# Edge ranks from per-partition bucket counts: rewritten part planning and per-tile rank bookkeeping in the first edge pass

A Trainium2 kernel in raw Bass, reviewed for correctness before it was run.

## The reference

~~~python
import numpy as np
import jax
import jax.numpy as jnp
def _softmax(x, axis=-1):
    return jax.nn.softmax(x, axis=axis)
def _gelu(x):
    return jax.nn.gelu(x, approximate=True)
def _silu(x):
    return jax.nn.silu(x)
def _sigmoid(x):
    return jax.nn.sigmoid(x)
def _layernorm(x, axis=-1, eps=1e-05):
    m = jnp.mean(x, axis=axis, keepdims=True)
    v = jnp.var(x, axis=axis, keepdims=True)
    return (x - m) / jnp.sqrt(v + eps)
def _scatter_add(tgt, idx, src, axis=0):
    return tgt.at[idx].add(src)
def _segment_sum(src, seg, n):
    return jax.ops.segment_sum(src, seg, n)
kernel_name = 'mk_gnn_resnorm_d2_gnn_r8_94182f'
def setup_inputs(seed: int=0):
    np.random.seed(seed)
    _w = jnp.asarray
    def _rec_inputs():
        import jax
        import jax.numpy as jnp
        _gk = jax.random.key(seed)
        x = -0.0003713 + 1 * jax.random.normal(jax.random.fold_in(_gk, 1), (12500, 128), jnp.float32)
        _s = jax.random.randint(jax.random.fold_in(_gk, 2), (200000,), 0, 12500, jnp.int32)
        _d = jax.random.randint(jax.random.fold_in(_gk, 3), (200000,), 0, 12500, jnp.int32)
        _loop = jnp.arange(12500, dtype=jnp.int32)
        src = jnp.concatenate([_s, _d, _loop])
        dst = jnp.concatenate([_d, _s, _loop])
        _o = jnp.argsort(dst, stable=True)
        src = src[_o]
        dst = dst[_o]
        edge_attr_50 = 0.000154925 + 1.00009 * jax.random.normal(jax.random.fold_in(_gk, 11), (412500, 50), jnp.float32)
        edge_weight = jax.random.uniform(jax.random.fold_in(_gk, 13), (412500,), jnp.float32, 0.0, 0.999998)
        return (x, src, dst, edge_attr_50, edge_weight)
    x, src, dst, edge_attr_50, edge_weight = _rec_inputs()
    def _L0_gnn_setup():
        import jax, jax.numpy as jnp
        import numpy as np
        EPS = 0.0
        key = jax.random.key(seed)
        kx, ke, kw, k1, k2 = jax.random.split(key, 5)
        N, E, D, H = (12500, 75000, 128, 128)
        x = jax.random.normal(kx, (N, D), dtype=jnp.float32)
        edge_index = jax.random.randint(ke, (2, E), 0, N, dtype=jnp.int64)
        edge_weight = jax.random.uniform(kw, (E,), dtype=jnp.float32)
        W1 = jax.random.normal(k1, (D, H), dtype=jnp.float32) * (1.0 / np.sqrt(D))
        b1 = jnp.zeros((H,), dtype=jnp.float32)
        W2 = jax.random.normal(k2, (H, D), dtype=jnp.float32) * (1.0 / np.sqrt(H))
        b2 = jnp.zeros((D,), dtype=jnp.float32)
        return {'x': x, 'edge_index': edge_index, 'edge_weight': edge_weight, 'W1': W1, 'b1': b1, 'W2': W2, 'b2': b2}
    _L0_gnn_all = _L0_gnn_setup()
    _L0_gnn_in = {k: v for k, v in _L0_gnn_all.items() if k in ('W1', 'b1', 'W2', 'b2')}
    del _L0_gnn_all
    def _L1_gnn_setup():
        import jax, jax.numpy as jnp
        import numpy as np
        CUTOFF = 10.0
        LOG2 = float(np.log(2.0))
        N_NODES = 6250
        N_EDGES = 100000
        IN_CH = 128
        FILTERS = 128
        OUT_CH = 128
        N_GAUSS = 50
        def _xavier(key, shape):
            fan_in, fan_out = (shape[1], shape[0])
            bound = float(np.sqrt(6.0 / (fan_in + fan_out)))
            return jax.random.uniform(key, shape, jnp.float32, -bound, bound)
        key = jax.random.key(seed)
        ks = jax.random.split(key, 10)
        h = jax.random.normal(ks[0], (N_NODES, IN_CH), jnp.float32)
        edge_index = jax.random.randint(ks[1], (2, N_EDGES), 0, N_NODES, jnp.int32)
        edge_weight = jax.random.uniform(ks[2], (N_EDGES,), jnp.float32) * CUTOFF
        edge_attr = jax.random.normal(ks[3], (N_EDGES, N_GAUSS), jnp.float32)
        return {'h': h, 'edge_index': edge_index, 'edge_weight': edge_weight, 'edge_attr': edge_attr, 'lin1_w': _xavier(ks[4], (FILTERS, IN_CH)), 'nn_w1': _xavier(ks[5], (FILTERS, N_GAUSS)), 'nn_b1': jnp.zeros((FILTERS,), jnp.float32), 'nn_w2': _xavier(ks[6], (FILTERS, FILTERS)), 'nn_b2': jnp.zeros((FILTERS,), jnp.float32), 'lin2_w': _xavier(ks[7], (OUT_CH, FILTERS)), 'lin2_b': jnp.zeros((OUT_CH,), jnp.float32)}
    _L1_gnn_all = _L1_gnn_setup()
    _L1_gnn_in = {k: v for k, v in _L1_gnn_all.items() if k in ('lin1_w', 'nn_w1', 'nn_b1', 'nn_w2', 'nn_b2', 'lin2_w', 'lin2_b')}
    del _L1_gnn_all
    return {'x': x, 'src': src, 'dst': dst, 'edge_attr_50': edge_attr_50, 'edge_weight': edge_weight, 'L0_gnn_W1': _L0_gnn_in['W1'], 'L0_gnn_b1': _L0_gnn_in['b1'], 'L0_gnn_W2': _L0_gnn_in['W2'], 'L0_gnn_b2': _L0_gnn_in['b2'], 'L1_gnn_lin1_w': _L1_gnn_in['lin1_w'], 'L1_gnn_nn_w1': _L1_gnn_in['nn_w1'], 'L1_gnn_nn_b1': _L1_gnn_in['nn_b1'], 'L1_gnn_nn_w2': _L1_gnn_in['nn_w2'], 'L1_gnn_nn_b2': _L1_gnn_in['nn_b2'], 'L1_gnn_lin2_w': _L1_gnn_in['lin2_w'], 'L1_gnn_lin2_b': _L1_gnn_in['lin2_b']}
def reference(x, src, dst, edge_attr_50, edge_weight, L0_gnn_W1, L0_gnn_b1, L0_gnn_W2, L0_gnn_b2, L1_gnn_lin1_w, L1_gnn_nn_w1, L1_gnn_nn_b1, L1_gnn_nn_w2, L1_gnn_nn_b2, L1_gnn_lin2_w, L1_gnn_lin2_b):
    import jax
    import jax.numpy as jnp
    def _L0_gnn_ref(x, edge_index, edge_weight, W1, b1, W2, b2):
        import jax, jax.numpy as jnp
        import numpy as np
        EPS = 0.0
        N = x.shape[0]
        src, dst = (edge_index[0], edge_index[1])
        msg = edge_weight[:, None] * x[src]
        agg = jax.ops.segment_sum(msg, dst, num_segments=N)
        out = (1.0 + EPS) * x + agg
        h = jax.nn.relu(out @ W1 + b1)
        return h @ W2 + b2
    def _L1_gnn_ref(h, edge_index, edge_weight, edge_attr, lin1_w, nn_w1, nn_b1, nn_w2, nn_b2, lin2_w, lin2_b):
        import jax, jax.numpy as jnp
        import numpy as np
        CUTOFF = 10.0
        LOG2 = float(np.log(2.0))
        N_NODES = 6250
        N_EDGES = 100000
        IN_CH = 128
        FILTERS = 128
        OUT_CH = 128
        N_GAUSS = 50
        def _xavier(key, shape):
            fan_in, fan_out = (shape[1], shape[0])
            bound = float(np.sqrt(6.0 / (fan_in + fan_out)))
            return jax.random.uniform(key, shape, jnp.float32, -bound, bound)
        n_nodes = h.shape[0]
        h1 = h @ lin1_w.T
        c = 0.5 * (jnp.cos(edge_weight * jnp.pi / CUTOFF) + 1.0)
        x = jax.nn.softplus(edge_attr @ nn_w1.T + nn_b1) - LOG2
        W = (jax.nn.softplus(x @ nn_w2.T + nn_b2) - LOG2) * c[:, None]
        msg = W * h1[edge_index[1]]
        agg = jax.ops.segment_sum(msg, edge_index[0], num_segments=n_nodes)
        h2 = h1 + agg
        return h2 @ lin2_w.T + lin2_b
    edge_index = jnp.stack([src, dst])
    x = _layernorm(x + _L0_gnn_ref(x, edge_index, edge_weight, L0_gnn_W1, L0_gnn_b1, L0_gnn_W2, L0_gnn_b2), axis=-1)
    x = _layernorm(x + _L1_gnn_ref(x, edge_index, edge_weight, edge_attr_50, L1_gnn_lin1_w, L1_gnn_nn_w1, L1_gnn_nn_b1, L1_gnn_nn_w2, L1_gnn_nn_b2, L1_gnn_lin2_w, L1_gnn_lin2_b), axis=-1)
    return x
_drawn_inputs = setup_inputs
def setup_inputs(seed=0):
    import zlib
    import numpy as np
    out = dict(_drawn_inputs(seed))
    spreads = {'L0_gnn_b1': (0.0, 0.1),
     'L0_gnn_b2': (0.0, 0.1),
     'L1_gnn_nn_b1': (0.0, 0.1),
     'L1_gnn_nn_b2': (0.0, 0.1),
     'L1_gnn_lin2_b': (0.0, 0.1)}
    factors = {}
    for name, (base, spread) in spreads.items():
        noise = np.random.default_rng([zlib.crc32(name.encode()), seed]).standard_normal(out[name].shape)
        drawn = base * np.exp(spread * noise) if base else spread * noise
        out[name] = jnp.asarray(drawn.astype(out[name].dtype))
    for name, factor in factors.items():
        out[name] = (out[name] * factor).astype(out[name].dtype)
    return out
~~~

## The kernel before

This version passed the check below.

Parts that the change does not touch are left out, as marked.

~~~python
from contextlib import ExitStack
import concourse.bass as bass
from concourse import mybir
D = 128
P = 128
N = 12500
E = 412500
GAUSS = 50
UNIT = 512
G = UNIT // P
UNITS = -(-N // UNIT)
NPAD = UNITS * UNIT
SUB = 8
HALF = SUB // 2
HE = HALF * P
TE = SUB * P
T = -(-E // TE)
EPAD = T * TE
NGRP = -(-T // P)
WIN = 42
KEEP = 3 * WIN
MAXJOBS = T * (-(-N // WIN))
LN_EPS = 1e-5
CREDIT = 4
CUTOFF = 10.0
PI = 3.141592653589793
MAGIC = 1.5 * 2.0 ** 23
NB = NPAD // P
RW = 132
BLOCK = 512
PARTS = 4
PT = -(-T // PARTS)
PART_COLS = PT * SUB
TURN = 3
SLOTS = TURN * PT
PART_ROWS = SLOTS * BLOCK
TABLES = 2
TABLE_PARTS = PARTS // TABLES
TABLE_TILES = TABLE_PARTS * PT
TABROWS = TABLE_PARTS * PART_ROWS
BEHIND = 4
SPIN = 6
SPIN0 = 3
SUMMING = T - PT - BEHIND
PAIRS = NB + SUB
PLAN_STEPS = 9
assert SUMMING % 2 == 0 and TABLE_TILES % 2 == 0
assert PT * TE // BLOCK + NB < SLOTS and NB < PT
def edge_network_kernel(nc, x_rows, x_cols, src_cols, dst_cols, w_cols, dst_rows,
                        attr_cols, W1, b1, W2, b2, lin1T, nn1T, nn2T, nnb2, lin2T, lin2b, out):
    f32, i32, i16, bf16 = mybir.dt.float32, mybir.dt.int32, mybir.dt.int16, mybir.dt.bfloat16
    ALU = mybir.AluOpType
    ACT = mybir.ActivationFunctionType
    AX = mybir.AxisListType
    ds = bass.ds
    ctx = ExitStack()
    with ctx:
        def sb(name, shape, dt):
            return ctx.enter_context(nc.sbuf_tensor(name, shape, dt))
        def sem(name):
            return ctx.enter_context(nc.semaphore(name))
        dst16 = nc.dram_tensor("dst16", [T, TE], i16, kind="Internal").ap()
        base_d = nc.dram_tensor("base_d", [NGRP * P, 1], i32, kind="Internal").ap()
        nwin_d = nc.dram_tensor("nwin_d", [NGRP * P, 1], i32, kind="Internal").ap()
        hid_d = nc.dram_tensor("hidden", [T + 1, 2, P, HE], f32, kind="Internal").ap()
        x1_d = nc.dram_tensor("x1_d", [NPAD, D], f32, kind="Internal").ap()
        h1_parts = nc.dram_tensor("h1_parts", [NPAD, 3 * D], bf16, kind="Internal").ap()
        spare = nc.dram_tensor("spare", [32, 16], f32, kind="Internal").ap()
        sorted_d = [nc.dram_tensor(f"sorted_messages{k}", [TABROWS + TE, RW], f32, kind="Internal").ap() for k in range(TABLES)]
        srci = sb("srci", [P, T * SUB], i32)
        dstf = sb("dstf", [P, T * SUB], f32)
        wgt = sb("wgt", [P, T * SUB], f32)
        rank = sb("rank", [P, T * SUB], f32)
        meta = sb("meta", [P, T * SUB, 2], f32)
        base = sb("base", [P, T + 1], i32)
        basef = sb("basef", [P, T], f32)
        nwin = sb("nwin", [P, T + 1], i32)
        ident = sb("ident", [P, P], f32)
        lower = sb("lower", [P, P], bf16)
        ones16 = sb("ones16", [P, P], bf16)
        bucket16 = sb("bucket16", [P, T * SUB], bf16)
        counts = sb("counts", [P, P], f32)
        seen = sb("seen", [P, NB], f32)
        before_col = sb("before_col", [P, NB], f32)
        upto = sb("upto", [P, NB], f32)
        ones = sb("ones", [P, 1], f32)
        slot_rows = sb("slot_rows", [P, SLOTS], f32)
        earlier = sb("earlier", [P, SUB, SUB], f32)
# ... lines 89 to 104 left out
        bank = [ctx.enter_context(nc.psum_tensor(f"bank{i}", [P, 512], f32)) for i in range(8)]
# ... lines 106 to 109 left out
        with ExitStack() as c0:
            def sb0(name, shape, dt):
                return c0.enter_context(nc.sbuf_tensor(name, shape, dt))
# ... lines 113 to 130 left out
            COLS = T * SUB
# ... lines 132 to 136 left out
            with nc.Block() as block:
                @block.sync
                def _(sp):
# ... lines 140 to 142 left out
                    sp.wait_ge(s_win, 1)
                    sp.dma_start(base_d[:, :].rearrange("(i p) o -> p i o", p=P), least[:, :].rearrange("p (i o) -> p i o", o=1), allow_slow_non_contiguous=True).then_inc(win_st, 16)
                    sp.dma_start(nwin_d[:, :].rearrange("(i p) o -> p i o", p=P), most[:, :].rearrange("p (i o) -> p i o", o=1), allow_slow_non_contiguous=True).then_inc(win_st, 16)
                    sp.wait_ge(win_st, 32)
                    sp.dma_start(base[:, 0:T], base_d[0:T, :].rearrange("t o -> o t").broadcast_to([P, T])).then_inc(s_tab, 16)
# ... lines 148 to 179 left out
                def _(pool):
# ... lines 181 to 189 left out
                    pool.memset(ident[:, :], 0.0).then_inc(s_pool, 1)
                    pool.memset(lower[:, :], 1.0).then_inc(s_pool, 1)
                    pool.memset(ones16[:, :], 1.0).then_inc(s_pool, 1)
                    pool.memset(before_col[:, :], 1.0).then_inc(s_pool, 1)
                    pool.memset(earlier[:, :, :], 1.0).then_inc(s_pool, 1)
                    pool.memset(zero16[:, :], 0.0).then_inc(s_pool, 1)
                    pool.wait_ge(padded, 5)
                    pool.memset(ones3[0:3, :], 1.0).then_inc(s_pool, 1)
# ... lines 198 to 202 left out
                    pool.iota(cols[:, :], pattern=[[1, P]], base=0, channel_multiplier=0,
                              allow_small_or_imprecise_dtypes=True).then_inc(s_pool, 1)
                    pool.iota(slot_rows[:, :], pattern=[[BLOCK, SLOTS]], base=0, channel_multiplier=0,
                              allow_small_or_imprecise_dtypes=True).then_inc(s_pool, 1)
                    pool.iota(pidx[:, :], pattern=[[0, 1]], base=0, channel_multiplier=1,
                              allow_small_or_imprecise_dtypes=True).then_inc(s_pool, 1)
                    pool.iota(spare_rows[:, :], pattern=[[P, SUB]], base=TABROWS, channel_multiplier=1,
                              allow_small_or_imprecise_dtypes=True).then_inc(s_pool, 1)
                    pool.wait_ge(s_pool, 18)
                    pool.affine_select(out=ident[:, :], in_=ident[:, :], compare_op=ALU.not_equal, fill=1.0,
# ... lines 213 to 229 left out
                def _(dve):
# ... lines 231 to 248 left out
                    for i in range(NGRP):
                        dve.wait_ge(dst_in[i], 16)
                        dve.tensor_reduce(least[0:g[i], i:i + 1], rows_i[0:g[i], i, :], axis=AX.X, op=ALU.min).then_inc(s_dv, 1)
                        dve.tensor_reduce(most[0:g[i], i:i + 1], rows_i[0:g[i], i, :], axis=AX.X, op=ALU.max).then_inc(s_dv, 1)
                    dve.wait_ge(s_dv, 2 * NGRP)
                    dve.tensor_tensor(most[:, :], most[:, :], least[:, :], ALU.subtract).then_inc(s_dv, 1)
                    dve.wait_ge(s_dv, 2 * NGRP + 1)
                    dve.tensor_scalar(span_f[:, :], most[:, :], (WIN - 1) / 2, 1.0 / WIN, ALU.subtract, ALU.mult).then_inc(s_dv, 1)
                    dve.wait_ge(s_dv, 2 * NGRP + 2)
                    dve.tensor_single_scalar(span_f[:, :], span_f[:, :], MAGIC, ALU.add).then_inc(s_dv, 1)
                    dve.wait_ge(s_dv, 2 * NGRP + 3)
                    dve.tensor_single_scalar(most[:, :], span_f[:, :], MAGIC - 1, ALU.subtract).then_inc(s_win, 1)
# ... lines 261 to 263 left out
                    dve.wait_ge(w_in, 16)
                    dve.tensor_scalar(turned, wgt[:, :], 1.0 / (2 * CUTOFF), MAGIC, ALU.mult, ALU.add).then_inc(turns_done, 1)
                    dve.wait_ge(turns_done, 1)
                    dve.tensor_scalar(turned, turned, MAGIC, -2 * CUTOFF, ALU.subtract, ALU.mult).then_inc(turns_done, 1)
                    dve.wait_ge(turns_done, 2)
                    dve.tensor_tensor(turned, wgt[:, :], turned, ALU.add).then_inc(turns_done, 1)
                    dve.wait_ge(s_pool, 18)
                    for k in range(3):
                        dve.tensor_scalar(past[:, k:k + 1], pidx[:, :], float(WIN * (k + 1)), -float(WIN) if k < 2 else -float(2 * NPAD),
                                          ALU.is_ge, ALU.mult).then_inc(past_set, 1)
                    for k in range(3):
                        dve.wait_ge(past_set, 3 + k)
                        dve.tensor_tensor(pidx[:, :], pidx[:, :], past[:, k:k + 1], ALU.add).then_inc(past_set, 1)
                    dve.wait_ge(bucketed, 1)
                    for b in range(NB):
                        dve.wait_ge(counted0, b)
                        count_bucket(dve, counts, bucket16, cols, hits, 0, b).then_inc(counted0, 1)
                    dve.wait_ge(s_tab, 32)
                    dve.tensor_copy(basef[:, :], base[:, 0:T])
        with ExitStack() as c1:
            def sb1(name, shape, dt):
                return c1.enter_context(nc.sbuf_tensor(name, shape, dt))
            with ExitStack() as c2:
                def sb2(name, shape, dt):
                    return c2.enter_context(nc.sbuf_tensor(name, shape, dt))
                gidx = [sb2(f"gidx{h}", [P, HALF], i32) for h in range(2)]
                xg = [sb2(f"xg{s}", [P, D], f32) for s in range(SUB)]
                onehot = sb2("onehot", [P, SUB, WIN], f32)
                rel = sb2("rel", [P, SUB], f32)
                oha = sb2("oha", [P, SUB, NB], bf16)
                count = sb2("count", [P, SUB, PAIRS], f32)
                pair = sb2("pair", [P, SUB, SUB], f32)
                hits = sb2("hits", [P, PART_COLS], bf16)
                attr = sb2("attr", [P, 2, HE], f32)
                soft1 = [sb2(f"soft1_{h}", [P, HE], f32) for h in range(2)]
                hid = sb2("hid", [P, 2, HE], f32)
                cnt_i, blocks_i = sb2("bucket_rows_i", [P, 1], i32), sb2("bucket_blocks_i", [P, 1], i32)
                blocks, next_row = sb2("bucket_blocks", [P, P], f32), sb2("next_row", [P, 1], f32)
                at_or_past, used = sb2("at_or_past", [P, SLOTS], bf16), sb2("used_rows", [P, SLOTS], f32)
                turns_f = sb2("turns_f", [P, 2], f32)
                weights_in = sem("weights_in")
                gidx_ready = [sem(f"gidx_ready{h}") for h in range(2)]
                summed, onehot_ready, fixed_set = sem("summed"), sem("onehot_ready"), sem("fixed_set")
                flushed, rel_set, passed, passed_sp = sem("flushed"), sem("rel_set"), sem("passed_pool"), sem("passed_sp")
                oha_set, counted, ahead_set, seen_set, pair_set, count_set, rank_set = (
                    sem(n) for n in ("oha_set", "counted", "ahead_set", "seen_set", "pair_set", "count_set", "rank_set"))
                above, in_tile = bank[6][:, 0:NB], bank[6][:, P:P + NB]
                fixed_cols, ahead = bank[7][:, 0:NB], bank[7][:, P:P + NB]
                fixed_earlier = bank[7][:, 2 * P:2 * P + SUB * SUB].rearrange("p (s r) -> p s r", s=SUB)
                bucket_counts, plan, planned, ends_ready, tail_steps = (
                    sem(n) for n in ("bucket_counts", "plan", "planned", "ends_ready", "tail_steps"))
                attr_padded, attr_in = sem("attr_padded"), sem("attr_in")
                z1_set, abs1, exp1, ln1, hid_set = (sem(n) for n in ("z1_set", "abs1", "exp1", "ln1", "hid_set"))
                hid_st = sem("hid_stored")
                blocks_cleared = sem("blocks_cleared")
                parts = [(q, q * PT, min((q + 1) * PT, T)) for q in range(PARTS)]
                def made(k, h):
# ... lines 321 to 323 left out
                with nc.Block() as block:
                    @block.sync
                    def _(sp):
# ... lines 327 to 336 left out
                        for k in range(TABLES):
                            with sp.Fori(k * TABLE_TILES, min((k + 1) * TABLE_TILES, T)) as t:
# ... lines 339 to 343 left out
                                row = sp.snap(end, min_val=0, max_val=TABROWS - BLOCK)
                                sp.dma_start(sorted_d[k][ds(row, BLOCK), :].rearrange("(p g) d -> p (g d)", p=P), zero[:, :]).then_inc(blocks_cleared, 16)
                        store_hidden(T)
                        for q in range(PARTS):
# ... lines 348 to 383 left out
                    def _(pool):
                        jobs = TileTable(pool, "pool0", nwin)
                        with pool.Fori(0, T) as t:
                            windows = jobs.windows()
                            with pool.Fori(0, windows):
                                j = jobs.number()
                                for s in range(SUB):
                                    if s == HALF + 1:
                                        jobs.read_ahead(t)
                                    if s % HALF == 0:
                                        pool.wait_ge(gidx_ready[s // HALF], j + 1)
                                    wait_apart(pool, summed, SUB * j + s + 1, passed)
                                    pool.indirect_dma_start(
                                        xg[s][:, :], None, x_rows,
                                        bass.IndirectOffsetOnAxis(ap=gidx[s // HALF][:, s % HALF:s % HALF + 1], axis=0),
                                    ).then_inc(gathered[s], 16)
                                jobs.step()
                    @block.tensor
                    def _(pe):
                        def plan_part(q):
                            pe.wait_ge(bucket_counts, NB + q * PT)
                            nc.tensor.matmul(bank[5][0:NB, 0:1], counts[:, 0:NB], ones[:, 0:1], start=True, stop=True).then_inc(planned, 1)
                            pe.wait_ge(plan, PLAN_STEPS * q + 3)
                            nc.tensor.matmul(bank[5][:, 128:128 + NB], blocks[0:NB, :], before_col[0:NB, :], start=True, stop=True)
                            nc.tensor.matmul(bank[5][:, 256:256 + NB], blocks[0:NB, :], upto[0:NB, :], start=True, stop=True)
                            nc.tensor.matmul(bank[5][0:NB, 384:385], upto[0:NB, :], blocks[0:NB, 0:1], start=True, stop=True).then_inc(planned, 1)
                            pe.wait_ge(plan, PLAN_STEPS * q + 5)
                            nc.tensor.matmul(bank[4][:, 0:SLOTS], ones16[0:NB, :], at_or_past[0:NB, :], start=True, stop=True).then_inc(planned, 1)
                        nc.tensor.matmul(bank[0][:, 0:WIN], lower[:, :], zero16[:, 0:WIN], start=True, stop=True).then_inc(summed, SUB)
                        for h in range(2):
                            nc.tensor.matmul(bank[2 + h][:, :], ident[:, :], zero[:, 0:HE], start=True, stop=True).then_inc(z1_set, 1)
                        pe.sem_inc(counted, 1)
                        jobs = TileTable(pe, "pe0", nwin)
                        for q, first, past_last in parts:
                            plan_part(q)
                            with pe.Fori(first, past_last) as t:
                                windows = jobs.windows()
                                pe.wait_ge(oha_set, t + 1)
                                pe.wait_ge(seen_set, t + 1)
                                for s in range(SUB):
                                    nc.tensor.matmul(above, lower[:, :], oha[:, s, :], start=(s == 0), stop=(s == SUB - 1))
                                for s in range(SUB):
                                    ins = nc.tensor.matmul(in_tile, ones16[:, :], oha[:, s, :], start=(s == 0), stop=(s == SUB - 1))
                                ins.then_inc(counted, 1)
                                with pe.Fori(0, windows):
                                    j = jobs.number()
                                    pe.wait_ge(flushed, j + 2)
                                    pe.wait_ge(onehot_ready, j + 1)
                                    for s in range(SUB):
                                        if s == HALF:
                                            jobs.read_ahead(t)
                                        pe.wait_ge(gathered[s], 16 * (j + 2))
                                        nc.tensor.matmul(bank[0][:, 0:WIN], xg[s][:, :], onehot[:, s, :],
                                                         start=(s == 0), stop=(s == SUB - 1)).then_inc(summed, 1)
                                    jobs.step()
                                for h in range(2):
                                    pe.wait_ge(attr_in, 16 * (t + 1))
                                    pe.wait_ge(hid_set, taken_up(t, h))
                                    nc.tensor.matmul(bank[2 + h][:, :], nn1[:, :], attr[:, h, :], start=True, stop=True).then_inc(z1_set, 1)
                                spin(nc, bank[1], ones3, bias3, SPIN0)
                    @block.vector
                    def _(dve):
# ... lines 446 to 450 left out
                        def wide(ap, n):
                            return ap.rearrange("p (s o) -> p s o", o=1).broadcast_to([P, SUB, n])
                        def tall(ap, n):
                            return ap.rearrange("p (o w) -> p o w", o=1).broadcast_to([P, SUB, n])
                        def add_window(node, job):
                            dve.wait_ge(flushed, job)
                            dve.tensor_tensor(aggT[:, ds(node, WIN)], aggT[:, ds(node, WIN)], bank[0][:, 0:WIN],
                                              ALU.add).then_inc(flushed, 1)
                        def hidden(t, h):
                            dve.wait_ge(ln1, made(t, h))
                            dve.wait_ge(hid_st, 16 * (t + 1))
                            dve.scalar_tensor_tensor(hid[:, h, :], bank[2 + h][:, :], 0.0, soft1[h][:, :], ALU.max, ALU.add).then_inc(hid_set, 1)
                        def plan_part(q):
                            base_row = q % TABLE_PARTS * PART_ROWS
                            dve.wait_ge(planned, 3 * q + 1)
                            dve.tensor_copy(cnt_i[0:NB, :], bank[5][0:NB, 0:1]).then_inc(plan, 1)
                            dve.wait_ge(plan, PLAN_STEPS * q + 1)
                            dve.tensor_single_scalar(blocks_i[0:NB, :], cnt_i[0:NB, :], 9, ALU.arith_shift_right).then_inc(plan, 1)
                            dve.wait_ge(plan, PLAN_STEPS * q + 2)
                            dve.tensor_single_scalar(blocks[0:NB, :], blocks_i[0:NB, 0:1].broadcast_to([NB, P]), 1.0, ALU.add).then_inc(plan, 1)
                            dve.wait_ge(planned, 3 * q + 2)
                            dve.tensor_single_scalar(next_row[0:NB, :], bank[5][0:NB, 384:385], float(BLOCK), ALU.mult).then_inc(plan, 1)
                            dve.wait_ge(plan, PLAN_STEPS * q + 4)
                            dve.tensor_single_scalar(at_or_past[0:NB, :], slot_rows[0:NB, :], next_row[0:NB, 0:1], ALU.is_ge).then_inc(plan, 1)
                            dve.wait_ge(seen_set, q * PT + 1)
                            dve.wait_ge(ahead_set, q * PT)
                            dve.tensor_scalar(seen[:, :], bank[5][:, 128:128 + NB], float(BLOCK), float(base_row), ALU.mult, ALU.add).then_inc(plan, 1)
                            dve.tensor_scalar(ends[:, q * PT:q * PT + NB], bank[5][:, 256:256 + NB], float(BLOCK), float(base_row - BLOCK),
                                              ALU.mult, ALU.add).then_inc(plan, 1)
                            dve.wait_ge(plan, PLAN_STEPS * q + 7)
                            dve.tensor_scalar(ends[:, q * PT + NB:(q + 1) * PT], bank[5][:, 256 + NB - 1:256 + NB], float(BLOCK), float(base_row),
                                              ALU.mult, ALU.add).then_inc(ends_ready, PT)
                            dve.wait_ge(planned, 3 * q + 3)
                            at = slice(q * SLOTS, (q + 1) * SLOTS)
                            dve.tensor_single_scalar(slot_node[:, at], bank[4][:, 0:SLOTS], float(P), ALU.mult)
                            dve.scalar_tensor_tensor(used[:, :], bank[4][:, 0:SLOTS], NB - 0.5, slot_rows[:, :], ALU.is_lt, ALU.mult).then_inc(plan, 1)
                            dve.wait_ge(plan, PLAN_STEPS * q + 8)
                            dve.tensor_single_scalar(slot_row[:, at], used[:, :], float(base_row), ALU.add).then_inc(plan, 1)
                            dve.wait_ge(plan, PLAN_STEPS * (q + 1))
                        dve.tensor_copy(fixed_cols, cols[:, 0:NB]).then_inc(fixed_set, 1)
                        dve.tensor_copy(fixed_earlier, earlier[:, :, :]).then_inc(fixed_set, 1)
                        dve.wait_ge(fixed_set, 2)
                        dve.sem_inc(flushed, 1)
                        jobs = TileTable(dve, "dve0", nwin, base)
                        last = dve.alloc_register("dve0_last_node")
                        dve.reg_mov(last, 0)
                        for q, first, past_last in parts:
                            plan_part(q)
                            with dve.Fori(first, past_last) as t:
                                here = dve.snap(t * SUB, min_val=0, max_val=(T - 1) * SUB)
                                dve.tensor_single_scalar(rel[:, :], dstf[:, ds(here, SUB)], basef[:, ds(t, 1)], ALU.subtract).then_inc(rel_set, 1)
                                dve.wait_ge(rank_set, t + 1)
                                dve.wait_ge(counted, t + 1)
                                dve.tensor_tensor(oha[:, :, :], tall(fixed_cols, NB), wide(bucket16[:, ds(here, SUB)], NB),
                                                  ALU.is_equal).then_inc(oha_set, 1)
                                windows = jobs.windows()
                                with dve.Fori(0, windows):
                                    j = jobs.number()
                                    node = jobs.first_node()
                                    before = dve.snap(last, min_val=0, max_val=NPAD - WIN)
                                    dve.wait_ge(rel_set, t + j + 1)
                                    dve.wait_ge(summed, SUB * (j + 1))
                                    for s in range(SUB):
                                        ins = dve.tensor_scalar(onehot[:, s, :], cols[:, 0:WIN], rel[:, s:s + 1], wgt[:, ds(here + s, 1)],
                                                                ALU.is_equal, ALU.mult)
                                    ins.then_inc(onehot_ready, 1)
                                    dve.wait_ge(x_loaded, 16)
                                    add_window(before, j + 1)
                                    dve.wait_ge(onehot_ready, j + 1)
                                    dve.tensor_single_scalar(rel[:, :], rel[:, :], float(WIN), ALU.subtract).then_inc(rel_set, 1)
                                    dve.reg_mov(last, node)
                                    jobs.read_ahead(t)
                                    jobs.step()
                                dve.tensor_tensor(pair[:, :, :], wide(bucket16[:, ds(here, SUB)], SUB), tall(bucket16[:, ds(here, SUB)], SUB),
                                                  ALU.is_equal).then_inc(pair_set, 1)
                                dve.wait_ge(counted, t + 2)
                                dve.wait_ge(seen_set, t + 1)
                                dve.tensor_tensor(ahead, above, seen[:, :], ALU.add).then_inc(ahead_set, 1)
                                dve.wait_ge(pair_set, 2 * t + 1)
                                dve.tensor_tensor(count[:, :, NB:PAIRS], pair[:, :, :], fixed_earlier, ALU.mult).then_inc(pair_set, 1)
                                dve.wait_ge(ahead_set, t + 1)
                                dve.tensor_tensor(seen[:, :], seen[:, :], in_tile, ALU.add).then_inc(seen_set, 1)
                                dve.wait_ge(oha_set, t + 1)
                                dve.tensor_tensor(count[:, :, 0:NB], oha[:, :, :], tall(ahead, NB), ALU.mult).then_inc(count_set, 1)
                                dve.wait_ge(pair_set, 2 * t + 2)
                                dve.wait_ge(count_set, t + 1)
                                dve.tensor_reduce(rank[:, ds(here, SUB)], count[:, :, :], axis=AX.X, op=ALU.add).then_inc(rank_set, 1)
                                hidden(t, 0)
                                if q + 1 < PARTS:
                                    dve.wait_ge(bucket_counts, NB + t)
                                    count_bucket(dve, counts, bucket16, cols, hits, q + 1, t - first).then_inc(bucket_counts, 1)
                                hidden(t, 1)
                        end = jobs.number()
                        before = dve.snap(last, min_val=0, max_val=NPAD - WIN)
                        dve.wait_ge(summed, SUB * (end + 1))
                        add_window(before, end + 1)
                        for h in range(2):
                            hidden(T, h)
                        dve.tensor_scalar(turns_f[:, 0:1], bank[5][:, 256 + NB - 1:256 + NB], TURN * ((PARTS - 1) * PT - SUMMING) + TURN - 0.5, 1.0 / (2 * TURN),
                                          ALU.add, ALU.mult).then_inc(tail_steps, 1)
                        dve.wait_ge(tail_steps, 1)
                        dve.tensor_single_scalar(turns_f[:, 1:2], turns_f[:, 0:1], MAGIC, ALU.add).then_inc(tail_steps, 1)
                        dve.wait_ge(tail_steps, 2)
                        dve.tensor_single_scalar(tail[:, :], turns_f[:, 1:2], MAGIC, ALU.subtract)
            layer0_nodes(nc, sem, sb1, aggT, x_rows, x1_d, h1_parts, w_sb, b1c, bias3, ones3, ident, eps, zero, spare, bank, landed)
        with ExitStack() as c4:
            layer1_edges(nc, sem, lambda n, s, d: c4.enter_context(nc.sbuf_tensor(n, s, d)), dst16, hid_d,
                         h1_parts, sorted_d, dstf, rank, meta, cols, basef, base, nwin, pidx, spare_rows,
                         ones3, landed, bias3, w_sb["nn2T"], bank, aggT, slot_node, slot_row, tail)
        with ExitStack() as c6:
            layer1_nodes(nc, sem, lambda n, s, d: c6.enter_context(nc.sbuf_tensor(n, s, d)), x1_d, aggT, w_sb["lin2T"],
# ... lines 562 to 605 left out
def in_pairs(engine, first, past_last, tile):
# ... lines 607 to 613 left out
    if past_last % 2:
        with engine.Fori(past_last - 1, past_last) as t:
            tile(t, 0)
def count_bucket(dve, counts, bucket16, cols, hits, q, b):
    first, past_last = q * PART_COLS, min((q + 1) * PART_COLS, T * SUB)
    return dve.tensor_scalar(hits[:, 0:past_last - first], bucket16[:, first:past_last], cols[:, bass.ds(b, 1)], 0.0,
# ... lines 620 to 625 left out
LN_STEPS = 2 + 3 * G
# ... lines 627 to 632 left out
Y_SET, VAR_SET, LN_DONE = 1, 1 + 2 * G, LN_STEPS
# ... lines 634 to 640 left out
def layer_norm_rows(dve, steps, passed, c, h, y, mean_var, std, rstd, rows):
    dve.reciprocal(rstd[:, :], std[:, :]).then_inc(steps, 1)
    wait_apart(dve, steps, ln_step(c, h, VAR_SET + 1), passed)
    for g in range(G):
        dve.tensor_scalar(rows[:, g, :], y[:, g, :], mean_var[:, g, 0:1], rstd[:, g:g + 1],
                          mybir.AluOpType.subtract, mybir.AluOpType.mult).then_inc(steps, 1)
def layer_norm_factors(dve, steps, passed, c, h, mean_var, std, rstd, shift):
    dve.reciprocal(rstd[:, :], std[:, :]).then_inc(steps, 1)
    wait_apart(dve, steps, ln_step(c, h, VAR_SET + 1), passed)
    dve.scalar_tensor_tensor(shift[:, :], mean_var[:, :, 0], -1.0, rstd[:, :],
                             mybir.AluOpType.mult, mybir.AluOpType.mult).then_inc(steps, G)
def in_turn(engine, *stages, before_end=None):
    deepest = 3
# ... lines 654 to 674 left out
def layer0_nodes(nc, sem, sbuf, aggT, x_rows, x1_d, h1_parts, w_sb, b1c, bias3, ones3, ident, eps, zero, spare, bank, landed):
    f32, bf16, i32 = mybir.dt.float32, mybir.dt.bfloat16, mybir.dt.int32
    ALU, ACT = mybir.AluOpType, mybir.ActivationFunctionType
# ... lines 678 to 690 left out
    with nc.Block() as block:
# ... lines 692 to 713 left out
        def _(pe):
            def first(c, h):
                k = h % 2
                pe.wait_ge(hid, freed(c, h))
                nc.tensor.matmul(bank[k][:, :], w_sb["W1"][:, :], aggT[:, unit_nodes(c, h)], start=True, stop=True).then_inc(up, 1)
            def second(c, h):
                k = h % 2
# ... lines 721 to 723 left out
                for g in range(G):
                    ins = nc.tensor.matmul(bank[2 + k][:, g * P:g * P + P], hidT[k][:, g, :], w_sb["W2"][:, :],
                                           start=False, stop=(g == G - 1))
                ins.then_inc(down, 1)
            def turn(c, h):
                k = h % 2
                pe.wait_ge(steps, ln_step(c, h, LN_DONE))
                pe.wait_ge(h1T_set, freed(c, h))
                for g in range(G):
                    ins = nc.tensor.transpose(bank[4 + k][:, g * P:g * P + P], x1[k][:, g, :], ident[:, :])
                ins.then_inc(turned, 1)
            def linear(c, h):
                k = h % 2
                pe.wait_ge(x1T_set, done(c, h))
                pe.wait_ge(h1_set, freed(c, h))
                for g in range(G):
                    ins = nc.tensor.matmul(bank[6 + k][:, g * P:g * P + P], x1T[k][:, g * P:g * P + P], w_sb["lin1T"][:, :],
                                           start=True, stop=True)
                ins.then_inc(lin, 1)
                nc.tensor.matmul(bank[4 + k][:, :], w_sb["lin1T"][:, :], x1T[k][:, :], start=True, stop=True).then_inc(h1T_made, 1)
            for s in (up, down, turned, lin, h1T_made):
                pe.sem_inc(s, CREDIT)
# ... lines 746 to 792 left out
        def _(dve):
            def residual(c, h):
# ... lines 795 to 797 left out
                dve.tensor_tensor(y[k][:, :, :], bank[2 + k][:, :].rearrange("p (g d) -> p g d", g=G),
                                  xr[k][:, :, :], ALU.add).then_inc(steps, 1)
                layer_norm_stats(dve, steps, passed, c, h, y[k], stats[k], mean_var[k])
            def norm(c, h):
# ... lines 802 to 820 left out
def layer1_edges(nc, sem, sbuf, dst16, hid_d, h1_parts, sorted_d, dstf, rank, meta, cols, basef, base, nwin,
# ... lines 822 to 855 left out
    with nc.Block() as block:
        @block.sync
        def _(sp):
# ... lines 859 to 871 left out
            def load_windows(t, b):
                windows = jobs.windows()
                with sp.Fori(0, windows):
# ... lines 875 to 878 left out
                    wait_apart(sp, taken, freed(j, 1), passed_sp)
                    sp.dma_start(h1w[0:KEEP, :], h1_parts[ds(node, WIN), :].rearrange("r (k d) -> k r d", k=3)).then_inc(h1w_in, 16)
                    jobs.read_ahead(t)
                    jobs.step()
# ... lines 883 to 885 left out
            def written():
                for b in range(2):
                    for h in range(2):
                        wait_apart(sp, landed[b][h], room(sp.snap(begun[b][3], min_val=0, max_val=MAXJOBS)), passed_sp)
            def load_blocks(c, k, table, used=True):
                row = sp.snap(at, min_val=0, max_val=TABROWS - TURN * BLOCK)
                if used:
                    wait_apart(sp, summed1, first_slot(c, k), passed_sp)
                sp.dma_start(block_rows[k][:, :, :, :].rearrange("p u g d -> p u (g d)"),
                             table[ds(row, TURN * BLOCK), :].rearrange("(u p g) d -> p u (g d)", u=TURN, p=P)).then_inc(block_in[k], 16)
            def tile_beside_sums(c, k, table):
                t = c * 2 + (alone + k)
# ... lines 898 to 926 left out
        def _(pe):
            jobs = TileTable(pe, "pe1", nwin)
            def second_layer(t, j, h):
# ... lines 930 to 932 left out
                for s in range(HALF):
                    ins = nc.tensor.matmul(bank[2 + h][:, s * P:s * P + P], hid[:, h, s * P:s * P + P], nn2T[:, :],
                                           start=False, stop=(s == HALF - 1))
                ins.then_inc(z2_set, 1)
            def take_h1(j, h):
                pe.wait_ge(oh_set, j + 2)
                pe.wait_ge(h1w_in, 16 * (j + 1))
                pe.wait_ge(msg_set, freed(j, h))
                for s in range(HALF):
                    at = h * HE + s * P
                    ins = nc.tensor.matmul(bank[4 + h][:, s * P:s * P + P], ohT[:, at:at + P], h1w[:, :], start=True, stop=True)
                ins.then_inc(taken, 1)
            def windows_of(t):
                windows = jobs.windows()
# ... lines 947 to 1122 left out
def layer1_nodes(nc, sem, sbuf, x1_d, aggT, lin2T, bias3, ones3, ident, eps, zero, spare, bank, out):
    f32 = mybir.dt.float32
    ALU, ACT = mybir.AluOpType, mybir.ActivationFunctionType
# ... lines 1126 to 1201 left out
_OUTS = [((NPAD, D), "float32")]
def kernel(x, src, dst, edge_attr_50, edge_weight, L0_gnn_W1, L0_gnn_b1, L0_gnn_W2, L0_gnn_b2,
# ... lines 1204 to 1230 left out
    args = {n: nc.dram_tensor(n, a.shape, mybir.dt.from_np(a.dtype), kind="ExternalInput").ap() for n, a in ins.items()}
    out = nc.dram_tensor("out", (NPAD, D), mybir.dt.float32, kind="ExternalOutput").ap()
# ... lines 1233 to 1236 left out
~~~

## The change

The change takes the per-tile rank matmuls off the tensor engine. Each part already has `counts`, the number of edges of every bucket in every partition, so one fp32 matmul with `lower` gives each partition its own starting offset inside each bucket. That offset plus the bucket's block start seeds `seen`, and each tile then advances `seen` by its own partition's bucket hits through a vector reduction. The PE/DVE handshake over `counted` disappears, and DVE's own `ahead` step and the two matmul groups per tile with it.

~~~diff
--- before.py
+++ after.py
@@ -42,9 +42,9 @@
 SPIN = 6
 SPIN0 = 3
 SUMMING = T - PT - BEHIND
 PAIRS = NB + SUB
-PLAN_STEPS = 9
+PLAN_STEPS = 10
 assert SUMMING % 2 == 0 and TABLE_TILES % 2 == 0
 assert PT * TE // BLOCK + NB < SLOTS and NB < PT
 def edge_network_kernel(nc, x_rows, x_cols, src_cols, dst_cols, w_cols, dst_rows,
                         attr_cols, W1, b1, W2, b2, lin1T, nn1T, nn2T, nnb2, lin2T, lin2b, out):
@@ -75,9 +75,9 @@
         base = sb("base", [P, T + 1], i32)
         basef = sb("basef", [P, T], f32)
         nwin = sb("nwin", [P, T + 1], i32)
         ident = sb("ident", [P, P], f32)
-        lower = sb("lower", [P, P], bf16)
+        lower = sb("lower", [P, P], f32)
         ones16 = sb("ones16", [P, P], bf16)
         bucket16 = sb("bucket16", [P, T * SUB], bf16)
         counts = sb("counts", [P, P], f32)
         seen = sb("seen", [P, NB], f32)
@@ -292,8 +292,9 @@
                 rel = sb2("rel", [P, SUB], f32)
                 oha = sb2("oha", [P, SUB, NB], bf16)
                 count = sb2("count", [P, SUB, PAIRS], f32)
                 pair = sb2("pair", [P, SUB, SUB], f32)
+                in_tile, block_start = sb2("in_tile", [P, NB], f32), sb2("block_start", [P, NB], f32)
                 hits = sb2("hits", [P, PART_COLS], bf16)
                 attr = sb2("attr", [P, 2, HE], f32)
                 soft1 = [sb2(f"soft1_{h}", [P, HE], f32) for h in range(2)]
                 hid = sb2("hid", [P, 2, HE], f32)
@@ -304,12 +305,11 @@
                 weights_in = sem("weights_in")
                 gidx_ready = [sem(f"gidx_ready{h}") for h in range(2)]
                 summed, onehot_ready, fixed_set = sem("summed"), sem("onehot_ready"), sem("fixed_set")
                 flushed, rel_set, passed, passed_sp = sem("flushed"), sem("rel_set"), sem("passed_pool"), sem("passed_sp")
-                oha_set, counted, ahead_set, seen_set, pair_set, count_set, rank_set = (
-                    sem(n) for n in ("oha_set", "counted", "ahead_set", "seen_set", "pair_set", "count_set", "rank_set"))
-                above, in_tile = bank[6][:, 0:NB], bank[6][:, P:P + NB]
-                fixed_cols, ahead = bank[7][:, 0:NB], bank[7][:, P:P + NB]
+                oha_set, tile_set, seen_set, pair_set, count_set, rank_set = (
+                    sem(n) for n in ("oha_set", "tile_set", "seen_set", "pair_set", "count_set", "rank_set"))
+                fixed_cols = bank[7][:, 0:NB]
                 fixed_earlier = bank[7][:, 2 * P:2 * P + SUB * SUB].rearrange("p (s r) -> p s r", s=SUB)
                 bucket_counts, plan, planned, ends_ready, tail_steps = (
                     sem(n) for n in ("bucket_counts", "plan", "planned", "ends_ready", "tail_steps"))
                 attr_padded, attr_in = sem("attr_padded"), sem("attr_in")
@@ -402,30 +402,23 @@
                     def _(pe):
                         def plan_part(q):
                             pe.wait_ge(bucket_counts, NB + q * PT)
                             nc.tensor.matmul(bank[5][0:NB, 0:1], counts[:, 0:NB], ones[:, 0:1], start=True, stop=True).then_inc(planned, 1)
+                            nc.tensor.matmul(bank[5][:, 400:400 + NB], lower[:, :], counts[:, 0:NB], start=True, stop=True)
                             pe.wait_ge(plan, PLAN_STEPS * q + 3)
                             nc.tensor.matmul(bank[5][:, 128:128 + NB], blocks[0:NB, :], before_col[0:NB, :], start=True, stop=True)
                             nc.tensor.matmul(bank[5][:, 256:256 + NB], blocks[0:NB, :], upto[0:NB, :], start=True, stop=True)
                             nc.tensor.matmul(bank[5][0:NB, 384:385], upto[0:NB, :], blocks[0:NB, 0:1], start=True, stop=True).then_inc(planned, 1)
                             pe.wait_ge(plan, PLAN_STEPS * q + 5)
                             nc.tensor.matmul(bank[4][:, 0:SLOTS], ones16[0:NB, :], at_or_past[0:NB, :], start=True, stop=True).then_inc(planned, 1)
-                        nc.tensor.matmul(bank[0][:, 0:WIN], lower[:, :], zero16[:, 0:WIN], start=True, stop=True).then_inc(summed, SUB)
+                        nc.tensor.matmul(bank[0][:, 0:WIN], ones16[:, :], zero16[:, 0:WIN], start=True, stop=True).then_inc(summed, SUB)
                         for h in range(2):
                             nc.tensor.matmul(bank[2 + h][:, :], ident[:, :], zero[:, 0:HE], start=True, stop=True).then_inc(z1_set, 1)
-                        pe.sem_inc(counted, 1)
                         jobs = TileTable(pe, "pe0", nwin)
                         for q, first, past_last in parts:
                             plan_part(q)
                             with pe.Fori(first, past_last) as t:
                                 windows = jobs.windows()
-                                pe.wait_ge(oha_set, t + 1)
-                                pe.wait_ge(seen_set, t + 1)
-                                for s in range(SUB):
-                                    nc.tensor.matmul(above, lower[:, :], oha[:, s, :], start=(s == 0), stop=(s == SUB - 1))
-                                for s in range(SUB):
-                                    ins = nc.tensor.matmul(in_tile, ones16[:, :], oha[:, s, :], start=(s == 0), stop=(s == SUB - 1))
-                                ins.then_inc(counted, 1)
                                 with pe.Fori(0, windows):
                                     j = jobs.number()
                                     pe.wait_ge(flushed, j + 2)
                                     pe.wait_ge(onehot_ready, j + 1)
@@ -472,20 +465,20 @@
                             dve.tensor_single_scalar(next_row[0:NB, :], bank[5][0:NB, 384:385], float(BLOCK), ALU.mult).then_inc(plan, 1)
                             dve.wait_ge(plan, PLAN_STEPS * q + 4)
                             dve.tensor_single_scalar(at_or_past[0:NB, :], slot_rows[0:NB, :], next_row[0:NB, 0:1], ALU.is_ge).then_inc(plan, 1)
                             dve.wait_ge(seen_set, q * PT + 1)
-                            dve.wait_ge(ahead_set, q * PT)
-                            dve.tensor_scalar(seen[:, :], bank[5][:, 128:128 + NB], float(BLOCK), float(base_row), ALU.mult, ALU.add).then_inc(plan, 1)
+                            dve.tensor_scalar(block_start[:, :], bank[5][:, 128:128 + NB], float(BLOCK), float(base_row), ALU.mult, ALU.add).then_inc(plan, 1)
                             dve.tensor_scalar(ends[:, q * PT:q * PT + NB], bank[5][:, 256:256 + NB], float(BLOCK), float(base_row - BLOCK),
                                               ALU.mult, ALU.add).then_inc(plan, 1)
                             dve.wait_ge(plan, PLAN_STEPS * q + 7)
+                            dve.tensor_tensor(seen[:, :], block_start[:, :], bank[5][:, 400:400 + NB], ALU.add).then_inc(plan, 1)
                             dve.tensor_scalar(ends[:, q * PT + NB:(q + 1) * PT], bank[5][:, 256 + NB - 1:256 + NB], float(BLOCK), float(base_row),
                                               ALU.mult, ALU.add).then_inc(ends_ready, PT)
                             dve.wait_ge(planned, 3 * q + 3)
                             at = slice(q * SLOTS, (q + 1) * SLOTS)
                             dve.tensor_single_scalar(slot_node[:, at], bank[4][:, 0:SLOTS], float(P), ALU.mult)
                             dve.scalar_tensor_tensor(used[:, :], bank[4][:, 0:SLOTS], NB - 0.5, slot_rows[:, :], ALU.is_lt, ALU.mult).then_inc(plan, 1)
-                            dve.wait_ge(plan, PLAN_STEPS * q + 8)
+                            dve.wait_ge(plan, PLAN_STEPS * q + 9)
                             dve.tensor_single_scalar(slot_row[:, at], used[:, :], float(base_row), ALU.add).then_inc(plan, 1)
                             dve.wait_ge(plan, PLAN_STEPS * (q + 1))
                         dve.tensor_copy(fixed_cols, cols[:, 0:NB]).then_inc(fixed_set, 1)
                         dve.tensor_copy(fixed_earlier, earlier[:, :, :]).then_inc(fixed_set, 1)
@@ -499,9 +492,8 @@
                             with dve.Fori(first, past_last) as t:
                                 here = dve.snap(t * SUB, min_val=0, max_val=(T - 1) * SUB)
                                 dve.tensor_single_scalar(rel[:, :], dstf[:, ds(here, SUB)], basef[:, ds(t, 1)], ALU.subtract).then_inc(rel_set, 1)
                                 dve.wait_ge(rank_set, t + 1)
-                                dve.wait_ge(counted, t + 1)
                                 dve.tensor_tensor(oha[:, :, :], tall(fixed_cols, NB), wide(bucket16[:, ds(here, SUB)], NB),
                                                   ALU.is_equal).then_inc(oha_set, 1)
                                 windows = jobs.windows()
                                 with dve.Fori(0, windows):
@@ -522,20 +514,19 @@
                                     jobs.read_ahead(t)
                                     jobs.step()
                                 dve.tensor_tensor(pair[:, :, :], wide(bucket16[:, ds(here, SUB)], SUB), tall(bucket16[:, ds(here, SUB)], SUB),
                                                   ALU.is_equal).then_inc(pair_set, 1)
-                                dve.wait_ge(counted, t + 2)
                                 dve.wait_ge(seen_set, t + 1)
-                                dve.tensor_tensor(ahead, above, seen[:, :], ALU.add).then_inc(ahead_set, 1)
+                                dve.wait_ge(oha_set, t + 1)
+                                dve.tensor_tensor(count[:, :, 0:NB], oha[:, :, :], tall(seen[:, :], NB), ALU.mult).then_inc(count_set, 1)
                                 dve.wait_ge(pair_set, 2 * t + 1)
                                 dve.tensor_tensor(count[:, :, NB:PAIRS], pair[:, :, :], fixed_earlier, ALU.mult).then_inc(pair_set, 1)
-                                dve.wait_ge(ahead_set, t + 1)
-                                dve.tensor_tensor(seen[:, :], seen[:, :], in_tile, ALU.add).then_inc(seen_set, 1)
-                                dve.wait_ge(oha_set, t + 1)
-                                dve.tensor_tensor(count[:, :, 0:NB], oha[:, :, :], tall(ahead, NB), ALU.mult).then_inc(count_set, 1)
+                                dve.tensor_reduce(in_tile[:, :], oha[:, :, :].rearrange("p s n -> p n s"), axis=AX.X, op=ALU.add).then_inc(tile_set, 1)
                                 dve.wait_ge(pair_set, 2 * t + 2)
                                 dve.wait_ge(count_set, t + 1)
                                 dve.tensor_reduce(rank[:, ds(here, SUB)], count[:, :, :], axis=AX.X, op=ALU.add).then_inc(rank_set, 1)
+                                dve.wait_ge(tile_set, t + 1)
+                                dve.tensor_tensor(seen[:, :], seen[:, :], in_tile[:, :], ALU.add).then_inc(seen_set, 1)
                                 hidden(t, 0)
                                 if q + 1 < PARTS:
                                     dve.wait_ge(bucket_counts, NB + t)
                                     count_bucket(dve, counts, bucket16, cols, hits, q + 1, t - first).then_inc(bucket_counts, 1)
~~~

## The check

The check is the build for the chip, then a run in the instruction-level simulator with its race detector on. The run must end, and the outputs must be finite and agree with the reference within bounds. The ways it can end:

A. it passes
B. a data race: two accesses to the same memory (SBUF, PSUM or DRAM) that nothing orders, a PSUM bank conflict among them
C. a semaphore race: a wait that different increments can meet, or an increment or clear that is not ordered with a wait and can change what the wait sees
D. deadlock or hang: instructions wait on each other for ever, whether the build finds the cycle, the simulator stops, or the run times out
E. NaN or inf turns up in an output or on the way
F. wrong values: finite, but they differ from the reference by more than the check allows
G. a read of memory that was never written or still holds another tile's data, or an access out of bounds
H. the build refuses the kernel: no space, an operand or instruction that the hardware rules do not allow, or a check of the builder such as low-precision accumulation
I. the chip stops the program with an error

## The review, before the run

Sizes: NB = 100, T = 403, PT = 101. The four parts hold 101, 101, 101 and 100 tiles.

**Bank 5 in `plan_part`, the riskiest place.** PE now runs:
- `matmul(bank[5][0:NB, 0:1], counts..., ones...).then_inc(planned, 1)`
- at once, `matmul(bank[5][:, 400:400 + NB], lower, counts...)`
- only then `pe.wait_ge(plan, PLAN_STEPS * q + 3)`

DVE wakes on `dve.wait_ge(planned, 3 * q + 1)`, which the first matmul satisfies. It then executes `tensor_copy(cnt_i[0:NB, :], bank[5][0:NB, 0:1])`.

Nothing orders that read against the second matmul's write. PE waits for `plan` only after issuing the write, and DVE's wait does not cover it. Columns 0 and 400..499 are disjoint, but both lie in the same 2 KiB bank. Partitions 0..99 of the read and 0..127 of the write share all four quadrants.

The Trainium skill's page on PSUM says a TensorE write and a VectorE access to one bank and quadrant collide even at different columns, and must be guarded by bank. The windows really overlap: a 100-column fp32 matmul follows back to back while DVE needs only a semaphore hop. This happens first at q = 0.

The old code had one matmul before the `plan + 3` wait, so PE stayed off bank 5 until the copy had finished. Moving the `planned` increment to the second matmul, or placing the new matmul after the `plan + 3` wait, would close it.

**Other bank 5 accesses.** Columns 400..499 fit in 512. DVE reads them after `planned` 3q+2, and PE completes in order. The next part's bank 5 writes wait for `bucket_counts`, which DVE raises after finishing the plan. `start=True` clears bits, not data, and each group is a single matmul. Safe.

**`plan` counts.** The increments are `cnt_i` 1, `blocks_i` 2, `blocks` 3, `next_row` 4, `at_or_past` 5, `block_start` 6, `ends` 7, `seen` 8, `used` 9 and `slot_row` 10. `PLAN_STEPS = 10` and the waits at +7 and +9 agree. PE's waits at +3 and +5 are unchanged in meaning.

**`counts`.** Both PE reads finish before `planned` 3q+2, and DVE overwrites `counts` only after the plan. Safe.

**Per-tile buffers.**
- `oha` is rewritten after `rank_set` t+1. Its readers, the `count` multiply and the `in_tile` reduce, are covered by `count_set` and `tile_set` waits in the same tile.
- `in_tile` is rewritten after `seen_set` t+1, which follows its last reader.
- `seen` is updated after `count_set` t+1 and `tile_set` t+1, and read after `seen_set` t+1.
- `block_start` is rewritten only after the whole previous plan.
- `tile_set` rises once per tile from zero. `seen_set` and `rank_set` keep their old initial credit.

**Removed handshake.** PE no longer reads `oha` and bank 6 is no longer used here. `onehot`, bank 0, `attr` and banks 2 and 3 keep their own semaphores. No new cycle appears.

**Values.** Ranks now run by partition, then tile, then column, and remain dense from 0 to count−1 per bucket. `lower` already meant strictly earlier partitions. Summing starts only after a part's tiles are written, so order within a bucket should not matter. Rows stay below 310,272, exact in fp32.

**Types and space.** `lower` is fp32 against fp32 `counts`. The bank 0 clearing matmul now uses bf16 `ones16` with bf16 `zero16`. The reduction writes fp32. Growth is about 1 KiB per partition, which probably fits, though not every allocation is shown.

The least trusted place is the unguarded second matmul into bank 5. The remaining doubt is whether the detector judges by bank or only by bytes.

A 0.18, B 0.73, C 0.02, D 0.01, E 0.005, F 0.02, G 0.01, H 0.02, I 0.005

Forecast: B.

## The result

The version failed with a data race.

~~~text
PsumBankConflict: PSUM bank conflict (core 0): DVE READ(bank5) and the earlier PE WRITE(bank5) both use PSUM bank 5, partitions 0-31, and nothing orders them: the earlier instruction is PE instruction #5 and engine DVE is only synchronized with PE instructions through #4. Two engines may not access one 2048-byte PSUM bank within the same 32-partition quadrant at the same time, reads included and whether or not their bytes overlap (here partitions 0-127 on PE and 0-99 on DVE): the bank is one single-ported RAM per partition and the hardware does not arbitrate. On trn2 the NEFF runs to completion and NRT reports TRAINIUM_NC_ERROR_TYPE_PSUM_COLLISION (NRT_EXEC_COMPLETED_WITH_ERR, code 1004), a colliding read can return corrupted data and a colliding Activation or DVE write is mostly dropped; measured for every pairing of a PE write, an Activation read or write and a DVE read or write in one block, clean across quadrants and across banks. Order the two with a semaphore wait, or put them on different banks. (neuron-cc's scheduler fences such pairs, in a pass concourse does not run; Tile serializes the accesses to each PSUM bank.)
Prior Instruction I-771 :  PE Matmult out=[dt.float32@bank5_set+400:[[512, 128], [1, 100]]] in=[dt.float32@counts_set:[[128, 128], [1, 100]], dt.float32@lower_set:[[128, 128], [1, 128]]] start_tensor_calc=True stop_tensor_calc=True tile_size=(128, 128) tile_position=(0, 0) 
Current Instruction I-1101 : DVE TensorCopy wait:S[planned]>=1 out=[dt.int32@bucket_rows_i_set:[[1, 100], [1, 1]]] in=[dt.float32@bank5_set:[[512, 100], [1, 1]]]  update:S[plan]++1
~~~

## The repair

A later version passed the same check. Against the failing version:

~~~diff
--- before.py
+++ after.py
@@ -397,20 +397,20 @@
                                         xg[s][:, :], None, x_rows,
                                         bass.IndirectOffsetOnAxis(ap=gidx[s // HALF][:, s % HALF:s % HALF + 1], axis=0),
                                     ).then_inc(gathered[s], 16)
                                 jobs.step()
                     @block.tensor
                     def _(pe):
                         def plan_part(q):
                             pe.wait_ge(bucket_counts, NB + q * PT)
                             nc.tensor.matmul(bank[5][0:NB, 0:1], counts[:, 0:NB], ones[:, 0:1], start=True, stop=True).then_inc(planned, 1)
+                            pe.wait_ge(plan, PLAN_STEPS * q + 3)
                             nc.tensor.matmul(bank[5][:, 400:400 + NB], lower[:, :], counts[:, 0:NB], start=True, stop=True)
-                            pe.wait_ge(plan, PLAN_STEPS * q + 3)
                             nc.tensor.matmul(bank[5][:, 128:128 + NB], blocks[0:NB, :], before_col[0:NB, :], start=True, stop=True)
                             nc.tensor.matmul(bank[5][:, 256:256 + NB], blocks[0:NB, :], upto[0:NB, :], start=True, stop=True)
                             nc.tensor.matmul(bank[5][0:NB, 384:385], upto[0:NB, :], blocks[0:NB, 0:1], start=True, stop=True).then_inc(planned, 1)
                             pe.wait_ge(plan, PLAN_STEPS * q + 5)
                             nc.tensor.matmul(bank[4][:, 0:SLOTS], ones16[0:NB, :], at_or_past[0:NB, :], start=True, stop=True).then_inc(planned, 1)
                         nc.tensor.matmul(bank[0][:, 0:WIN], ones16[:, :], zero16[:, 0:WIN], start=True, stop=True).then_inc(summed, SUB)
                         for h in range(2):
                             nc.tensor.matmul(bank[2 + h][:, :], ident[:, :], zero[:, 0:HE], start=True, stop=True).then_inc(z1_set, 1)
                         jobs = TileTable(pe, "pe0", nwin)
~~~

## Why

The fault is in the tensor engine's `plan_part`. After the first matmul, `matmul(bank[5][0:NB, 0:1], counts[:, 0:NB], ones[:, 0:1], ...).then_inc(planned, 1)`, the change puts a second one: `matmul(bank[5][:, 400:400 + NB], lower[:, :], counts[:, 0:NB], ...)`. It carries no increment and stands before `pe.wait_ge(plan, PLAN_STEPS * q + 3)`.

On the vector engine, `dve.wait_ge(planned, 3 * q + 1)` is met by the first matmul alone. The copy `dve.tensor_copy(cnt_i[0:NB, :], bank[5][0:NB, 0:1])` may then run. The second matmul may be writing the same bank at that moment.

The order that would be needed is missing in both directions:
- DVE has waited only for the first matmul, so it knows nothing of the second.
- PE has not waited for the copy. Its next wait, `plan` at 10q + 3, stands after the second matmul.

The message fits this term by term. The prior instruction writes `bank5_set+400` from `counts_set` and `lower_set`, which is the new matmul. The current one waits `S[planned]>=1` and reads column 0 of bank 5 into `bucket_rows_i_set`. The value 1 is 3q + 1 at q = 0, so this is the first part. DVE is synchronized with PE through #4, and the write is #5.

The columns 0 and 400 to 499 do not overlap. The 512 fp32 columns of `bank[5]` are one 2 KiB bank, and PE writes partitions 0-127 while DVE reads 0-99. The Trainium skill's page on PSUM counts any such pair as a collision, whichever columns are touched.

The version before had the same first matmul and the same copy. It was safe because the next PE write to bank 5 came after the `plan` wait.

The repair moves that one wait, `pe.wait_ge(plan, PLAN_STEPS * q + 3)`, above the `lower` matmul and changes nothing else. `plan` reaches 10q + 3 only after three steps:
- the copy raises it to 10q + 1;
- `blocks_i` raises it to 10q + 2;
- `blocks` raises it to 10q + 3.

Each of the last two waits for the step before it, so the copy has finished when PE passes.

The next DVE read of bank 5, for `next_row`, waits for `planned` at 3q + 2. That is raised by the last of the four matmuls now behind the wait. Matmuls complete in program order, so the wait covers the `lower` matmul as well, and the later read of columns 400 to 499 for `seen` follows it on DVE. This is a real order and not a silenced check. No cycle arises, because DVE reaches 10q + 3 with nothing from PE beyond the first matmul.

The new `PLAN_STEPS`, the waits at +7 and +9, `block_start`, the `in_tile` reduction, the fp32 `lower` and the removal of `counted` and `ahead_set` are unchanged by the repair. They passed with it, so they play no part.

The tool stopped at its first finding. Parts q = 1 to 3 have the same shape and would presumably be flagged too; that is not run. Raising `planned` from the second matmul instead of the first would also order the pair; that is not run either.

## On a chip

Yes, it can do harm where the two accesses coincide. The Trainium skill's page on PSUM measured a TensorE write against a VectorE access of one bank and quadrant as a hardware error (status 1004), with colliding reads mostly returning wrong data, and here the bucket counts read into `cnt_i` would be at risk. Nothing shown times the two instructions on a chip, so how often they would meet is open.

## The review in hindsight

The review was right, in letter and in place. The deciding step was to ask what `planned` at 3q + 1 really covers: "PE waits for `plan` only after issuing the write, and DVE's wait does not cover it." It then compared the accesses by bank and quadrant instead of by column, which is the ground the tool gave. The position of the `plan` wait, which it named, is also what the repair changes; "placing the new matmul after the `plan + 3` wait" is the passing version.

One sentence goes beyond its evidence: "The windows really overlap". No timing was shown, and none was needed, since the message rests on the missing order within one bank and quadrant, not on timing. Its remaining doubt, whether the detector judges by bank or by bytes, is settled by the message: "whether or not their bytes overlap".

The lines it called safe, such as the `plan` counts, the per-tile buffers and the removed handshake, are borne out by the repaired version, which passed without changing them.

## What to carry to other kernels

When a matmul is added after one that already signals another engine, check what that signal still covers: a wait met by the earlier matmul says nothing of the later one. Compare PSUM accesses of different engines by 2 KiB bank and 32-partition quadrant, not by columns; a free stretch of columns in a bank in use is not a free place. For each write into a shared bank, find the wait that puts it after the other engine's previous access, read or write, and the wait that holds that engine's next access until the write is done, and see that the new instruction stands between the two.
